# Reordered software pipeline of the attention phase: key normalisation moved from GpSimd to VectorE, and per-batch steps resequenced on all four compute engines

A Trainium2 kernel in raw Bass, reviewed for correctness before it was run.

## The reference

~~~python
import numpy as np
import jax
import jax.numpy as jnp
def _softmax(x, axis=-1):
    return jax.nn.softmax(x, axis=axis)
def _gelu(x):
    return jax.nn.gelu(x, approximate=True)
def _silu(x):
    return jax.nn.silu(x)
def _sigmoid(x):
    return jax.nn.sigmoid(x)
def _layernorm(x, axis=-1, eps=1e-05):
    m = jnp.mean(x, axis=axis, keepdims=True)
    v = jnp.var(x, axis=axis, keepdims=True)
    return (x - m) / jnp.sqrt(v + eps)
def _scatter_add(tgt, idx, src, axis=0):
    return tgt.at[idx].add(src)
def _segment_sum(src, seg, n):
    return jax.ops.segment_sum(src, seg, n)
kernel_name = 'mk_adaln_d1_jaxref_r8_25ebad'
def setup_inputs(seed: int=0):
    np.random.seed(seed)
    _w = jnp.asarray
    def _L0_attn_setup():
        import jax, jax.numpy as jnp
        import numpy as np
        B, S, HID = (2, 256, 256)
        H, KV, D = (8, 2, 32)
        SW = 64
        SCALAR = 256.0
        EPS = 1e-06
        THETA = 1000000.0
        SOFTCAP = 30.0
        def _layernorm_unit(x, eps=EPS):
            x = x.astype(jnp.float32)
            mu = jnp.mean(x, axis=-1, keepdims=True)
            xc = x - mu
            var = jnp.mean(xc * xc, axis=-1, keepdims=True)
            return xc * jax.lax.rsqrt(var + eps)
        def _rope_cache(seq_len, head_dim, theta):
            inv_freq = 1.0 / theta ** (jnp.arange(0, head_dim, 2, dtype=jnp.float32) / head_dim)
            pos = jnp.arange(seq_len, dtype=jnp.float32)
            freqs = pos[:, None] * inv_freq[None, :]
            emb = jnp.concatenate([freqs, freqs], axis=-1)
            return (jnp.cos(emb), jnp.sin(emb))
        def _rotate_half(x):
            x1, x2 = jnp.split(x, 2, axis=-1)
            return jnp.concatenate([-x2, x1], axis=-1)
        key = jax.random.key(seed)
        ks = jax.random.split(key, 5)
        sc = 0.02
        return {'hidden_states': jax.random.normal(ks[0], (B, S, HID), dtype=jnp.float32), 'Wq': jax.random.normal(ks[1], (H * D, HID), dtype=jnp.float32) * sc, 'Wk': jax.random.normal(ks[2], (KV * D, HID), dtype=jnp.float32) * sc, 'Wv': jax.random.normal(ks[3], (KV * D, HID), dtype=jnp.float32) * sc, 'Wo': jax.random.normal(ks[4], (HID, HID), dtype=jnp.float32) * sc}
    _L0_attn_in = _L0_attn_setup()
    def _L0_ffn_setup():
        import jax, jax.numpy as jnp
        import numpy as np
        DIM = 256
        INTER = 176
        E = 16
        TOPK = 4
        G = 4
        TOPK_G = 2
        N_SHARED = 2
        ROUTE_SCALE = 1.0
        INIT_STD = 0.02
        B, S = (1, 256)
        key = jax.random.key(seed)
        ks = jax.random.split(key, 9)
        std = INIT_STD
        x = jax.random.normal(ks[0], (B, S, DIM), jnp.float32)
        gate_w = jax.random.normal(ks[1], (E, DIM), jnp.float32) * std
        expert_bias = jnp.zeros((E,), jnp.float32)
        w1 = jax.random.normal(ks[2], (E, DIM, INTER), jnp.float32) * std
        w3 = jax.random.normal(ks[3], (E, DIM, INTER), jnp.float32) * std
        w2 = jax.random.normal(ks[4], (E, INTER, DIM), jnp.float32) * std
        sh = N_SHARED * INTER
        sw1 = jax.random.normal(ks[5], (DIM, sh), jnp.float32) * std
        sw3 = jax.random.normal(ks[6], (DIM, sh), jnp.float32) * std
        sw2 = jax.random.normal(ks[7], (sh, DIM), jnp.float32) * std
        return {'x': x, 'gate_w': gate_w, 'expert_bias': expert_bias, 'w1': w1, 'w2': w2, 'w3': w3, 'sw1': sw1, 'sw2': sw2, 'sw3': sw3}
    _L0_ffn_in = _L0_ffn_setup()
    _L0_c = _w((lambda *s: np.random.randn(*s).astype(np.float32) * 0.05)(8, 256))
    _L0_wmod = _w((lambda *s: np.random.randn(*s).astype(np.float32) * 0.05)(256, 6 * 256) * 256 ** (-0.5))
    _d = {'L0_attn_hidden_states': _L0_attn_in['hidden_states'], 'L0_attn_Wq': _L0_attn_in['Wq'], 'L0_attn_Wk': _L0_attn_in['Wk'], 'L0_attn_Wv': _L0_attn_in['Wv'], 'L0_attn_Wo': _L0_attn_in['Wo'], 'L0_ffn_gate_w': _L0_ffn_in['gate_w'], 'L0_ffn_expert_bias': _L0_ffn_in['expert_bias'], 'L0_ffn_w1': _L0_ffn_in['w1'], 'L0_ffn_w2': _L0_ffn_in['w2'], 'L0_ffn_w3': _L0_ffn_in['w3'], 'L0_ffn_sw1': _L0_ffn_in['sw1'], 'L0_ffn_sw2': _L0_ffn_in['sw2'], 'L0_ffn_sw3': _L0_ffn_in['sw3'], 'L0_c': _L0_c, 'L0_wmod': _L0_wmod}
    _x0 = _d['L0_attn_hidden_states']
    _d['L0_attn_hidden_states'] = jax.random.normal(jax.random.fold_in(jax.random.key(seed), 1), (8, 256, 256), dtype=_x0.dtype)
    del _x0
    return _d
def reference(L0_attn_hidden_states, L0_attn_Wq, L0_attn_Wk, L0_attn_Wv, L0_attn_Wo, L0_ffn_gate_w, L0_ffn_expert_bias, L0_ffn_w1, L0_ffn_w2, L0_ffn_w3, L0_ffn_sw1, L0_ffn_sw2, L0_ffn_sw3, L0_c, L0_wmod):
    def _L0_attn_ref(hidden_states, Wq, Wk, Wv, Wo):
        import jax, jax.numpy as jnp
        import numpy as np
        B, S, HID = (2, 256, 256)
        H, KV, D = (8, 2, 32)
        SW = 64
        SCALAR = 256.0
        EPS = 1e-06
        THETA = 1000000.0
        SOFTCAP = 30.0
        def _layernorm_unit(x, eps=EPS):
            x = x.astype(jnp.float32)
            mu = jnp.mean(x, axis=-1, keepdims=True)
            xc = x - mu
            var = jnp.mean(xc * xc, axis=-1, keepdims=True)
            return xc * jax.lax.rsqrt(var + eps)
        def _rope_cache(seq_len, head_dim, theta):
            inv_freq = 1.0 / theta ** (jnp.arange(0, head_dim, 2, dtype=jnp.float32) / head_dim)
            pos = jnp.arange(seq_len, dtype=jnp.float32)
            freqs = pos[:, None] * inv_freq[None, :]
            emb = jnp.concatenate([freqs, freqs], axis=-1)
            return (jnp.cos(emb), jnp.sin(emb))
        def _rotate_half(x):
            x1, x2 = jnp.split(x, 2, axis=-1)
            return jnp.concatenate([-x2, x1], axis=-1)
        b, s, _ = hidden_states.shape
        q = jnp.einsum('bsh,oh->bso', hidden_states, Wq).reshape(b, s, H, D).transpose(0, 2, 1, 3)
        k = jnp.einsum('bsh,oh->bso', hidden_states, Wk).reshape(b, s, KV, D).transpose(0, 2, 1, 3)
        v = jnp.einsum('bsh,oh->bso', hidden_states, Wv).reshape(b, s, KV, D).transpose(0, 2, 1, 3)
        cos, sin = _rope_cache(s, D, THETA)
        cos = cos[None, None]
        sin = sin[None, None]
        q = q * cos + _rotate_half(q) * sin
        k = k * cos + _rotate_half(k) * sin
        q = _layernorm_unit(q) * SCALAR
        k = _layernorm_unit(k)
        v = _layernorm_unit(v)
        rep = H // KV
        k = jnp.repeat(k, rep, axis=1)
        v = jnp.repeat(v, rep, axis=1)
        scores = jnp.einsum('bhqd,bhkd->bhqk', q, k) / jnp.sqrt(jnp.float32(D))
        i = jnp.arange(s)[:, None]
        j = jnp.arange(s)[None, :]
        allowed = (j <= i) & (j > i - SW)
        mask = jnp.where(allowed, 0.0, -jnp.inf).astype(scores.dtype)
        scores = scores + mask
        scores = jnp.tanh(scores / SOFTCAP) * SOFTCAP
        probs = jax.nn.softmax(scores.astype(jnp.float32), axis=-1).astype(v.dtype)
        out = jnp.einsum('bhqk,bhkd->bhqd', probs, v)
        out = out.transpose(0, 2, 1, 3).reshape(b, s, H * D)
        return jnp.einsum('bso,ho->bsh', out, Wo)
    def _L0_ffn_ref(x, gate_w, expert_bias, w1, w2, w3, sw1, sw2, sw3):
        import jax, jax.numpy as jnp
        import numpy as np
        DIM = 256
        INTER = 176
        E = 16
        TOPK = 4
        G = 4
        TOPK_G = 2
        N_SHARED = 2
        ROUTE_SCALE = 1.0
        INIT_STD = 0.02
        B, S = (1, 256)
        b, s, d = x.shape
        T = b * s
        xf = x.reshape(T, d)
        scores = jax.nn.sigmoid(xf @ gate_w.T)
        original_scores = scores
        scores = scores + expert_bias
        sg = scores.reshape(T, G, E // G)
        group_scores = sg.max(axis=-1)
        _, gidx = jax.lax.top_k(group_scores, TOPK_G)
        gmask = jnp.zeros((T, G), bool).at[jnp.arange(T)[:, None], gidx].set(True)
        masked = jnp.where(gmask[:, :, None], sg, -jnp.inf).reshape(T, E)
        _, idx = jax.lax.top_k(masked, TOPK)
        w = jnp.take_along_axis(original_scores, idx, axis=1)
        w = w / jnp.sum(w, axis=-1, keepdims=True)
        w = w * ROUTE_SCALE
        cw = jnp.zeros((T, E), x.dtype).at[jnp.arange(T)[:, None], idx].add(w)
        h = jax.nn.silu(jnp.einsum('td,edh->teh', xf, w1)) * jnp.einsum('td,edh->teh', xf, w3)
        y = jnp.einsum('teh,ehd,te->td', h, w2, cw)
        z = jax.nn.silu(xf @ sw1) * (xf @ sw3) @ sw2
        return (y + z).reshape(b, s, d)
    x = L0_attn_hidden_states
    mod = (_silu(L0_c) @ L0_wmod).reshape(L0_c.shape[0], 6, 1, -1)
    sa, ca, ga, sb, cb, gb = (mod[:, 0], mod[:, 1], mod[:, 2], mod[:, 3], mod[:, 4], mod[:, 5])
    ga = (2 * (ga >= 0) - 1) * jnp.maximum(jnp.abs(ga), 0.25)
    gb = (2 * (gb >= 0) - 1) * jnp.maximum(jnp.abs(gb), 0.25)
    h = _layernorm(x, axis=-1) * (1 + ca) + sa
    x = x + ga * _L0_attn_ref(h, L0_attn_Wq, L0_attn_Wk, L0_attn_Wv, L0_attn_Wo)
    h = _layernorm(x, axis=-1) * (1 + cb) + sb
    x = x + gb * _L0_ffn_ref(h, L0_ffn_gate_w, L0_ffn_expert_bias, L0_ffn_w1, L0_ffn_w2, L0_ffn_w3, L0_ffn_sw1, L0_ffn_sw2, L0_ffn_sw3)
    return x
_drawn_inputs = setup_inputs
def setup_inputs(seed=0):
    import zlib
    import numpy as np
    out = dict(_drawn_inputs(seed))
    spreads = {'L0_ffn_expert_bias': (0.0, 0.8)}
    factors = {'L0_attn_Wq': 3.422,
     'L0_attn_Wk': 3.396,
     'L0_attn_Wv': 2.682,
     'L0_attn_Wo': 2.671,
     'L0_ffn_gate_w': 8.0,
     'L0_ffn_w1': 8.0,
     'L0_ffn_w2': 8.0,
     'L0_ffn_w3': 8.0,
     'L0_ffn_sw1': 8.0,
     'L0_ffn_sw2': 8.0,
     'L0_ffn_sw3': 8.0}
    for name, (base, spread) in spreads.items():
        noise = np.random.default_rng([zlib.crc32(name.encode()), seed]).standard_normal(out[name].shape)
        drawn = base * np.exp(spread * noise) if base else spread * noise
        out[name] = jnp.asarray(drawn.astype(out[name].dtype))
    for name, factor in factors.items():
        out[name] = (out[name] * factor).astype(out[name].dtype)
    return out
~~~

## The kernel before

This version passed the check below.

Parts that the change does not touch are left out, as marked.

~~~python
from contextlib import ExitStack
import numpy as np
import concourse.bass as bass
from concourse import mybir
ALU = mybir.AluOpType
ACT = mybir.ActivationFunctionType
AX = mybir.AxisListType
F32 = mybir.dt.float32
F32R = mybir.dt.float32r
BF16 = mybir.dt.bfloat16
U32 = mybir.dt.uint32
P = 128
B, S, HID = 8, 256, 256
QT = S // P
NT = B * QT
KC = HID // P
H, KV, D = 8, 2, 32
REP = H // KV
QKV = (H + 2 * KV) * D
NG = H + 2 * KV
WINDOW = 64
SOFTCAP = 30.0
Q_SCALE = 256.0
THETA = 1000000.0
SCORE_TO_TANH = Q_SCALE / float(np.sqrt(np.float32(D))) / SOFTCAP
MASKED_P = float(np.exp(np.float32(-SOFTCAP)))
LN_EPS, QK_EPS = 1e-5, 1e-6
E, INTER, TOPK, G, TOPK_G = 16, 176, 4, 4, 2
EG = E // G
SHARED = 2
NE = E + SHARED
HA = 112
HB = INTER - HA
HW = INTER + HB
GE = 3
SLOTS = 2 * GE
NG_E = NE // GE
UNITS = GE * NT
FAR = 1e30
K1, K0, SC = 128, 192, 320
PC = 384
# ... lines 42 to 58 left out
def build(nc, a, out):
    with ExitStack() as whole:
        def sb(name, shape, dt=F32, ctx=whole):
            return ctx.enter_context(nc.sbuf_tensor(name, shape, dt))
        mod_rows = nc.dram_tensor("mod_rows", [B, 4, HID], F32, kind="Internal").ap()
# ... lines 64 to 69 left out
        w = named({
# ... lines 71 to 81 left out
            "raw_in": whole.enter_context(nc.semaphore("w_raw_in")),
            "high_done": whole.enter_context(nc.semaphore("w_high_done")),
            "low_done": whole.enter_context(nc.semaphore("w_low_done")),
# ... lines 85 to 112 left out
def attention(nc, a, mod_rows, x1, h2h, h2l, gate_t, ident, w):
    with ExitStack() as ctx:
        def sb(name, shape, dt=F32):
            return ctx.enter_context(nc.sbuf_tensor(name, shape, dt))
        def sem(name):
            return ctx.enter_context(nc.semaphore(name))
# ... lines 119 to 178 left out
        sc_ps = ctx.enter_context(nc.psum_tensor("sc_ps", [P, REP, 512], F32))
        tp = ctx.enter_context(nc.psum_tensor("tp", [P, KC, S], F32))
        qkv_ps = ctx.enter_context(nc.psum_tensor("qkv_ps", [P, QT, 512], F32))
        pv = ctx.enter_context(nc.psum_tensor("pv", [P, 512], F32))
# ... lines 183 to 203 left out
        def _(sp):
# ... lines 205 to 215 left out
            load_expert(sp, a, w, 0)
            sp.dma_start(ident[:], a["ident"]).then_inc(s.w_in, 16)
            sp.dma_start(wqkv[:], a["wqkv"]).then_inc(s.w_in, 16)
            sp.dma_start(rope[:], a["rope"]).then_inc(s.w_in, 16)
# ... lines 220 to 234 left out
        def _(pool):
# ... lines 236 to 238 left out
            pool.memset(w.tick_src[:], 0.0).then_inc(s.pool_consts, 1)
            def first_rstd(b):
                pool.wait_ge(s.var_eps, b + 1)
                pool.tensor_tensor(rstd[:], veps[:], minus_half[:, 0:QT], ALU.pow).then_inc(s.rstd_done, 1)
            def rotate_sin(b):
                pool.wait_ge(s.qkv_done, b + 1)
                after(pool, s.rot_done, b)
                half = D // 2
                for t in range(QT):
                    src = qkv[:, t, 0:(H + KV) * D].rearrange("p (g d) -> p g d", d=D)
                    dst = rsin[:, t].rearrange("p (g d) -> p g d", d=D)
                    for lo, frm in ((0, half), (half, 0)):
                        tab = rope[:, 1, t, lo:lo + half].unsqueeze(1).to_broadcast([P, H + KV, half])
                        pool.tensor_tensor(dst[:, :, lo:lo + half], src[:, :, frm:frm + half], tab, ALU.mult).then_inc(s.rsin_done, 1)
            def group_rstd(b):
                pool.wait_ge(s.rn_eps, b + 1)
                pool.tensor_tensor(rn[:], meansq[:], minus_half[:], ALU.pow).then_inc(s.rn_done, 1)
            def normed_kv(b, p):
                after(pool, s.k_t, b)
                after(pool, s.pv_mm, 2 * b - 2)
                pool.wait_ge(s.rn_done, b + 1)
                for t in range(QT):
                    pool.tensor_tensor(
                        v[:, p, t, :, 0:D], qkv[:, t, (H + KV) * D:].rearrange("p (g d) -> p g d", d=D),
                        rn[:, t * NG + H + KV:(t + 1) * NG].unsqueeze(2).to_broadcast([P, KV, D]), ALU.mult).then_inc(s.v_done, 1)
                for t in range(QT):
                    for c in range(KV):
                        pool.tensor_scalar(kn[:, t, c], qkv[:, t, (H + c) * D:(H + c + 1) * D].unsqueeze(1).to_broadcast([P, REP, D]),
                                           rn[:, t * NG + H + c:t * NG + H + c + 1], None, ALU.mult).then_inc(s.k_done, 1)
            def modulate(b, p):
                pool.wait_ge(s.xhat2_done, (b + 1) * QT)
                pool.tensor_tensor(scaled2[:], xhat2[:], mod[:, p, 2:3].to_broadcast([P, QT, HID]), ALU.mult).then_inc(s.scaled2_done, 1)
                pool.wait_ge(s.scaled2_done, b + 1)
                after(pool, s.h2_t, b)
                pool.tensor_tensor(h2b[:], scaled2[:], mod[:, p, 1:2].to_broadcast([P, QT, HID]), ALU.add).then_inc(s.h2_done, 1)
            def step(b, p, lead=False, here=False, lag=False):
                if lead and isinstance(b, int) and b < 0:
                    pool.wait_ge(s.pool_consts, 4)
                    first_rstd(0)
                    pool.wait_ge(s.cols_mm, 1)
                    pool.wait_ge(s.rows_mm, 1)
                    pool.memset(probs[:, :, :, SC:PC], MASKED_P).then_inc(s.probs_set, 1)
                    pool.wait_ge(s.w_in, 64)
                if lead:
                    rotate_sin(b + 1)
                    group_rstd(b + 1)
                if lag:
                    pool.wait_ge(s.var2_eps, b)
                    pool.tensor_tensor(rstd2[:], veps2[:], minus_half[:, 0:QT], ALU.pow).then_inc(s.rstd2_done, 1)
                if lead:
                    normed_kv(b + 1, 1 - p)
                if lag:
                    modulate(b - 1, 1 - p)
                if lead and not (isinstance(b, int) and b == B - 2):
                    first_rstd(b + 2)
                if lag:
                    pool.wait_ge(s.h2t_done, b)
                    pool.wait_ge(s.h2h_done, b)
                    high, low = (x[:, bass.ds(b - 1, 1)].rearrange("p o c q -> p (o c q)") for x in (h2h, h2l))
                    pool.tensor_tensor(low, h2t[:].rearrange("p c q -> p (c q)"), high.bitcast(F32), ALU.subtract).then_inc(s.h2l_done, 1)
                if here and not (isinstance(b, int) and b >= SLOTS):
                    split_expert(pool, w, b, b)
            batches(pool, step)
        @block.scalar
        def _(act):
            act.wait_ge(s.c_in, 16)
            act.activation(ct_tanh[:], ct[:], ACT.Tanh, scale=0.5).then_inc(s.ct_tanh_done, 1)
            act.wait_ge(s.rows_mm, 1)
            act.activation(rows[:].rearrange("b r h -> b (r h)")[:, 0:512], sc_ps[0:B, 0, :], ACT.Copy).then_inc(s.rows_copied, 1)
            act.activation(rows[:].rearrange("b r h -> b (r h)")[:, 512:1024], sc_ps[0:B, 1, :], ACT.Copy).then_inc(s.rows_copied, 1)
            act.wait_ge(s.w_in, 64)
            act.activation(wqkvh[:], wqkv[:], ACT.Copy).then_inc(s.wqkvh_done, 1)
            act.activation(mask[:], mask_f[:], ACT.Copy).then_inc(s.mask_set, 1)
            act.activation(ident_b[:], ident[:], ACT.Copy).then_inc(s.mask_set, 1)
            act.wait_ge(s.wo_in, 32)
            act.activation(woh[:], wo[:], ACT.Copy).then_inc(s.woh_done, 1)
            act.wait_ge(s.cols_done, 2)
            def modulated(b):
# ... lines 317 to 323 left out
            def copy_qkv(b):
                act.wait_ge(s.qkv_mm, b + 1)
                after(act, s.q_done, b)
                after(act, s.k_done, b * QT * KV)
                after(act, s.v_done, b * QT)
                act.activation(qkv[:], qkv_ps[:, :, 0:QKV], ACT.Copy).then_inc(s.qkv_done, 1)
            def square(b):
                act.wait_ge(s.centered, b + 1)
                after(act, s.sumsq_done, b)
                act.activation(squares[:], qkv[:], ACT.Square).then_inc(s.squared, 1)
            def copy_qkt(b, p):
                after(act, s.scores_mm, 2 * b - 2)
                act.wait_ge(s.q_t, b + 1)
                act.activation(qt[:, p], tp[:], ACT.Copy).then_inc(s.qt_done, 1)
                act.wait_ge(s.k_t, b + 1)
                act.activation(kt[:, p].rearrange("p g q -> p (g q)"), qkv_ps[:, 0, :], ACT.Copy).then_inc(s.kt_done, 1)
            def cap(b, g):
                n = b * 2 + g
                act.wait_ge(s.scores_mm, n + 1)
                after(act, s.probs_done, n)
                act.activation(capped[:], sc_ps[:, :, 0:SC], ACT.Tanh, scale=SCORE_TO_TANH).then_inc(s.tanh_done, 1)
            def exps(b, g):
                n = b * 2 + g
                act.wait_ge(s.tanh_done, n + 1)
                act.wait_ge(s.pool_consts, 4)
                act.wait_ge(s.probs_set, 1)
                after(act, s.pv_mm, 2 * b)
                act.activation(probs[:, g, :, 0:SC], capped[:], ACT.Exp, scale=SOFTCAP).then_inc(s.probs_done, 1)
            def step(b, p, lead=False, here=False, lag=False):
                if lead:
                    modulated(b + 1)
                if here:
                    cap(b, 0)
                if lag:
                    act.wait_ge(s.attn_t, b)
                    after(act, s.wo_mm, b - 1)
                    act.activation(oth[:], tp[:], ACT.Copy).then_inc(s.oth_done, 1)
                if lead:
                    copy_qkv(b + 1)
                if here:
                    exps(b, 0)
                    cap(b, 1)
                if lead:
                    square(b + 1)
                if here:
                    exps(b, 1)
                if lag:
                    act.wait_ge(s.h2_t, b)
                    after(act, s.logits_mm, b - 1)
                    after(act, s.h2l_done, b - 1)
                    act.activation(h2t[:], tp[:], ACT.Copy).then_inc(s.h2t_done, 1)
                    act.activation(h2h[:, bass.ds(b - 1, 1)].rearrange("p o c q -> p (o c q)"), tp[:].rearrange("p c q -> p (c q)"),
                                   ACT.Copy).then_inc(s.h2h_done, 1)
                    act.wait_ge(s.logits_mm, b)
                    act.activation(gate_t[:, bass.ds(b * 2 - 2, QT)], pv[:, 0:QT * E].rearrange("p (t e) -> p t e", e=E),
                                   ACT.Tanh, scale=0.5).then_inc(s.gate_done, 1)
                if lead:
                    copy_qkt(b + 1, 1 - p)
            batches(act, step)
        @block.vector
        def _(dve):
            def gate_dve():
                dve.memset(tick[:], 0.0)
            dve.wait_ge(s.ct_tanh_done, 1)
            dve.tensor_scalar(ct_tanh[:], ct_tanh[:], 0.5, 0.5, ALU.mult, ALU.add).then_inc(s.consts_set, 1)
            dve.wait_ge(s.consts_set, 1)
            dve.tensor_tensor(ct_silu[:], ct_tanh[:], ct[:], ALU.mult).then_inc(s.ct_silu_done, 1)
            dve.wait_ge(s.cols_mm, 1)
            cols = pv[:, 0:4 * B].rearrange("p (m b) -> p m b", b=B)
            dve.tensor_copy(mod_cols[:, 0:2], cols[:, 0:2]).then_inc(s.cols_done, 1)
            dve.tensor_scalar(mod_cols[:, 2:4], cols[:, 2:4], 1.0, None, ALU.add).then_inc(s.cols_done, 1)
            dve.wait_ge(s.rows_copied, 2)
            dve.tensor_scalar(rows[:, 2], rows[:, 2], 1.0, None, ALU.add).then_inc(s.rows_done, 1)
            gates = rows[:, 0:4:3]
            dve.tensor_scalar(rows_neg[:], gates, -1.0, None, ALU.mult).then_inc(s.rows_neg_done, 1)
            dve.tensor_scalar(rows_sign[:], gates, 0.0, None, ALU.is_ge).then_inc(s.rows_sign_done, 1)
            dve.wait_ge(s.rows_neg_done, 1)
            dve.tensor_tensor(rows_neg[:], rows_neg[:], gates, ALU.max).then_inc(s.rows_neg_done, 1)
            dve.wait_ge(s.rows_sign_done, 1)
            dve.tensor_scalar(rows_sign[:], rows_sign[:], 2.0, -1.0, ALU.mult, ALU.add).then_inc(s.rows_sign_done, 1)
            dve.wait_ge(s.rows_neg_done, 2)
            dve.wait_ge(s.rows_sign_done, 2)
            dve.scalar_tensor_tensor(out=gates, in0=rows_neg[:], scalar=0.25, in1=rows_sign[:], op0=ALU.max, op1=ALU.mult).then_inc(s.rows_done, 1)
            dve.wait_ge(s.wqkvh_done, 1)
            dve.tensor_tensor(wqkvl[:], wqkv[:], wqkvh[:].bitcast(F32), ALU.subtract).then_inc(s.wqkvl_done, 1)
            dve.wait_ge(s.woh_done, 1)
            dve.tensor_tensor(wol[:], wo[:], woh[:].bitcast(F32), ALU.subtract).then_inc(s.wol_done, 1)
            def layernorm1(b):
                if isinstance(b, int):
                    if b % 2 == 0:
# ... lines 414 to 425 left out
                dve.wait_ge(s.mv_done, 2 * b + 2)
                dve.tensor_scalar(veps[:], mv[:, :, 1], LN_EPS, None, ALU.add).then_inc(s.var_eps, 1)
                after(dve, s.xhat_t, b)
                dve.wait_ge(s.rstd_done, b + 1)
                for t in range(QT):
                    dve.tensor_scalar(xhat[:, t], x1[:, bass.ds(b * 2 + t, 1)].rearrange("p o h -> p (o h)"), mv[:, t, 0:1], rstd[:, t:t + 1],
                                      ALU.subtract, ALU.mult).then_inc(s.xhat_done, 1)
            def rotate_cos(b):
                dve.wait_ge(s.qkv_done, b + 1)
                for t in range(QT):
                    tab = rope[:, 0, t].unsqueeze(1).to_broadcast([P, H + KV, D])
                    dve.tensor_tensor(rcos[:, t].rearrange("p (g d) -> p g d", d=D), qkv[:, t, 0:(H + KV) * D].rearrange("p (g d) -> p g d", d=D),
                                      tab, ALU.mult).then_inc(s.rcos_done, 1)
            groups = qkv[:].rearrange("p t (g d) -> p (t g) d", d=D)
            def centre(b):
                dve.wait_ge(s.rcos_done, (b + 1) * QT)
                dve.wait_ge(s.rsin_done, (b + 1) * 2 * QT)
                dve.tensor_tensor(qkv[:, :, 0:(H + KV) * D], rcos[:], rsin[:], ALU.add).then_inc(s.rot_done, 1)
                dve.wait_ge(s.rot_done, b + 1)
                dve.tensor_reduce(sums[:], groups, AX.X, ALU.add).then_inc(s.sums_done, 1)
                dve.wait_ge(s.sums_done, b + 1)
                dve.scalar_tensor_tensor(out=groups, in0=sums[:].unsqueeze(2).to_broadcast([P, QT * NG, D]), scalar=-1.0 / D, in1=groups,
                                         op0=ALU.mult, op1=ALU.add).then_inc(s.centered, 1)
            def mean_square(b):
                dve.wait_ge(s.squared, b + 1)
                dve.tensor_reduce(sumsq[:], squares[:].rearrange("p t (g d) -> p (t g) d", d=D), AX.X, ALU.add).then_inc(s.sumsq_done, 1)
                dve.wait_ge(s.sumsq_done, b + 1)
                dve.tensor_scalar(meansq[:], sumsq[:], 1.0 / D, QK_EPS, ALU.mult, ALU.add).then_inc(s.rn_eps, 1)
            def normed_q(b):
                dve.wait_ge(s.rn_done, b + 1)
                after(dve, s.q_t, b)
                dve.tensor_tensor(qn[:].rearrange("p t (g d) -> p t g d", d=D), qkv[:, :, 0:H * D].rearrange("p t (g d) -> p t g d", d=D),
                                  rn[:].rearrange("p (t g) -> p t g", g=NG)[:, :, 0:H].unsqueeze(3).to_broadcast([P, QT, H, D]),
                                  ALU.mult).then_inc(s.q_done, 1)
            def normalise(b, g):
                n = b * 2 + g
                dve.wait_ge(s.pv_mm, n + 1)
                o = pv[:, 0:QT * REP * (D + 1)].rearrange("p (t h d) -> p t h d", t=QT, h=REP)
                after(dve, s.attn_done, n)
                dve.reciprocal(rden[:].unsqueeze(3), o[:, :, :, D:D + 1]).then_inc(s.rden_done, 1)
                if g == 0:
                    after(dve, s.attn_t, b)
                dve.wait_ge(s.rden_done, n + 1)
                dve.tensor_tensor(attn[:, :, g * REP * D:(g + 1) * REP * D].rearrange("p t (h d) -> p t h d", d=D), o[:, :, :, 0:D],
                                  rden[:].unsqueeze(3).to_broadcast([P, QT, REP, D]), ALU.mult).then_inc(s.attn_done, 1)
            def residual(b, p):
                dve.wait_ge(s.wo_mm, b + 1)
                dve.wait_ge(mod_in[p], 8 * (b - p) + 16)
                dve.tensor_tensor(gated[:], qkv_ps[:, 1].rearrange("p (t h) -> p t h", t=QT), mod[:, p, 0:1].to_broadcast([P, QT, HID]), ALU.mult)\
                    .then_inc(s.gated_done, 1)
                dve.wait_ge(s.gated_done, b + 1)
                x1_b = x1[:, bass.ds(b * 2, QT)]
                dve.tensor_tensor(x1_b, gated[:], x1_b, ALU.add).then_inc(s.x1_done, 1)
            def layernorm2(b):
# ... lines 480 to 487 left out
                dve.wait_ge(s.mv2_done, 2 * b + 2)
                dve.tensor_scalar(veps2[:], mv2[:, :, 1], LN_EPS, None, ALU.add).then_inc(s.var2_eps, 1)
            def normed2(b):
                after(dve, s.scaled2_done, b)
                dve.wait_ge(s.rstd2_done, b + 1)
                for t in range(QT):
                    dve.tensor_scalar(xhat2[:, t], x1[:, bass.ds(b * 2 + t, 1)].rearrange("p o h -> p (o h)"), mv2[:, t, 0:1], rstd2[:, t:t + 1],
                                      ALU.subtract, ALU.mult).then_inc(s.xhat2_done, 1)
            def step(b, p, lead=False, here=False, lag=False):
                if lead:
                    if isinstance(b, int) and b < 0:
                        layernorm1(0)
                    dve.wait_ge(s.ht_done, (b + 2) * KC)
                    dve.wait_ge(s.hth_done, (b + 2) * KC)
                    after(dve, s.qkv_mm, b + 1)
                    dve.tensor_tensor(htl[:], ht[:], hth[:].bitcast(F32), ALU.subtract).then_inc(s.htl_done, 1)
                if lag:
                    dve.wait_ge(s.oth_done, b)
                    after(dve, s.wo_mm, b - 1)
                    dve.tensor_tensor(otl[:], tp[:], oth[:].bitcast(F32), ALU.subtract).then_inc(s.otl_done, 1)
                if lead:
                    rotate_cos(b + 1)
                if here:
                    normalise(b, 0)
                if lead:
                    centre(b + 1)
                if lag:
                    residual(b - 1, 1 - p)
                    layernorm2(b - 1)
                if lead:
                    mean_square(b + 1)
                if lag:
                    normed2(b - 1)
                if lead:
                    normed_q(b + 1)
                if here:
                    normalise(b, 1)
                if lead and not (isinstance(b, int) and b == B - 2):
                    layernorm1(b + 2)
            batches(dve, step)
        @block.tensor
        def _(pe):
            pe.wait_ge(s.ct_silu_done, 1)
            pe.wait_ge(s.wmod_in, 16)
            for m in range(4):
                for k in range(KC):
                    mm = pe.matmul(pv[:, m * B:(m + 1) * B], wmod[:, k, m * P:(m + 1) * P], ct_silu[:, k], start=(k == 0), stop=(k == KC - 1))
            mm.then_inc(s.cols_mm, 1)
            for m in range(2):
                for k in range(KC):
                    mm = pe.matmul(sc_ps[0:B, m], ct_silu[:, k], wmod[:, k, 512 + m * 512:1024 + m * 512], start=(k == 0), stop=(k == KC - 1))
            mm.then_inc(s.rows_mm, 1)
            def split3(out_ap, xh, xl, wh, wl):
                n = len(xh)
                for k in range(n):
                    pe.matmul(out_ap, xh[k], wh[k], start=(k == 0), stop=False)
                    pe.matmul(out_ap, xh[k], wl[k], start=False, stop=False)
                    mm = pe.matmul(out_ap, xl[k], wh[k], start=False, stop=(k == n - 1))
                return mm
            def turn_xhat(b):
                pe.wait_ge(s.xhat_done, (b + 1) * QT)
                if isinstance(b, int) and b == 0:
                    pe.wait_ge(s.w_in, 64)
                else:
                    pe.wait_ge(s.qt_done, b)
                for t in range(QT):
                    for c in range(KC):
                        mm = pe.transpose(tp[:, c, t * P:(t + 1) * P], xhat[:, t, c * P:(c + 1) * P], ident[:])
                mm.then_inc(s.xhat_t, 1)
            def project(b):
                pe.wait_ge(s.htl_done, b + 1)
                pe.wait_ge(s.hth_done, (b + 1) * KC)
                if isinstance(b, int) and b == 0:
                    pe.wait_ge(s.wqkvl_done, 1)
                else:
                    pe.wait_ge(s.kt_done, b)
                    after(pe, s.gated_done, b - 2)
                for t in range(QT):
                    mm = split3(qkv_ps[:, t, 0:QKV], [hth[:, c, t * P:(t + 1) * P] for c in range(KC)], [htl[:, c, t * P:(t + 1) * P] for c in range(KC)],
                                [wqkvh[:, c] for c in range(KC)], [wqkvl[:, c] for c in range(KC)])
                mm.then_inc(s.qkv_mm, 1)
            def turn_qk(b, lag):
                pe.wait_ge(s.q_done, b + 1)
                pe.wait_ge(s.ht_done, (b + 1) * KC)
                pe.wait_ge(s.hth_done, (b + 1) * KC)
                if lag:
                    pe.wait_ge(s.h2t_done, b - 1)
                    pe.wait_ge(s.h2h_done, b - 1)
                for t in range(QT):
                    for c in range(KV):
                        mm = pe.transpose(tp[:, c, t * P:(t + 1) * P], qn[:, t, c * P:(c + 1) * P], ident[:])
                mm.then_inc(s.q_t, 1)
                pe.wait_ge(s.k_done, (b + 1) * QT * KV)
                pe.wait_ge(s.qkv_done, b + 1)
                for t in range(QT):
                    for c in range(KV):
                        mm = pe.transpose(qkv_ps[:, 0, c * S + t * P:c * S + (t + 1) * P], kn[:, t, c].rearrange("p r d -> p (r d)"), ident[:])
                mm.then_inc(s.k_t, 1)
            def scores(b, p, g):
                n = b * 2 + g
                if g == 0:
                    pe.wait_ge(s.qt_done, b + 1)
                    pe.wait_ge(s.kt_done, b + 1)
                if isinstance(b, int) and n == 0:
                    pe.wait_ge(s.rows_copied, 2)
                else:
                    pe.wait_ge(s.tanh_done, n)
                pe.wait_ge(s.mask_set, 2)
                for j in range(REP):
                    pe.matmul(sc_ps[:, j, 0:SC], ident_b[:], mask[:], start=True, stop=False, skip_group_check=True)
                for j in range(REP):
                    r = slice(j * D, (j + 1) * D)
                    pe.matmul(sc_ps[:, j, 0:K1], kt[r, p, g, P:S], qt[r, p, g, P:S], start=False, stop=False, skip_group_check=True, tile_position=(j * D, 0))
                for j in range(REP):
                    r = slice(j * D, (j + 1) * D)
                    mm = pe.matmul(sc_ps[:, j, K1:SC], kt[r, p, g, 0:P], qt[r, p, g, 0:K0], start=False, stop=True, skip_group_check=True, tile_position=(j * D, 0))
                mm.then_inc(s.scores_mm, 1)
            def weigh(b, p, g):
                n = b * 2 + g
                o = pv[:, 0:QT * REP * (D + 1)].rearrange("p (t h d) -> p t h d", t=QT, h=REP)
                pe.wait_ge(s.probs_done, n + 1)
                pe.wait_ge(s.pool_consts, 4)
# ... lines 610 to 620 left out
                for j in range(REP):
                    pe.matmul(o[:, 1, j], probs[:, g, j, 2 * P:3 * P], v[:, p, 0, g], start=True, stop=False, skip_group_check=True)
                    mm = pe.matmul(o[:, 1, j], probs[:, g, j, 0:P], v[:, p, 1, g], start=False, stop=True, skip_group_check=True)
                mm.then_inc(s.pv_mm, 1)
            def step(b, p, lead=False, here=False, lag=False):
                if lead:
# ... lines 627 to 631 left out
                if lag:
# ... lines 633 to 640 left out
                    for t in range(QT):
                        for c in range(KC):
                            mm = pe.transpose(tp[:, c, t * P:(t + 1) * P], attn[:, t, c * P:(c + 1) * P], ident[:])
                    mm.then_inc(s.attn_t, 1)
                if here:
                    weigh(b, p, 0)
                if lag:
                    pe.wait_ge(s.otl_done, b)
                    pe.wait_ge(s.oth_done, b)
                    pe.wait_ge(s.wol_done, 1)
                    if lead:
                        pe.wait_ge(s.qkv_done, b + 2)
                    else:
                        after(pe, s.gated_done, b - 1)
                    for t in range(QT):
                        mm = split3(qkv_ps[:, 1, t * HID:(t + 1) * HID], [oth[:, c, t * P:(t + 1) * P] for c in range(KC)],
                                    [otl[:, c, t * P:(t + 1) * P] for c in range(KC)], [woh[:, c] for c in range(KC)], [wol[:, c] for c in range(KC)])
                    mm.then_inc(s.wo_mm, 1)
                if here:
                    scores(b, p, 1)
                    weigh(b, p, 1)
                if lag:
                    pe.wait_ge(s.h2_done, b)
                    pe.wait_ge(s.otl_done, b)
                    for t in range(QT):
                        for c in range(KC):
                            mm = pe.transpose(tp[:, c, t * P:(t + 1) * P], h2b[:, t, c * P:(c + 1) * P], ident[:])
                    mm.then_inc(s.h2_t, 1)
                    pe.wait_ge(s.h2t_done, b)
                    if here:
                        pe.wait_ge(s.attn_done, 2 * b + 2)
                    else:
                        pe.wait_ge(s.gate_done, b - 1)
                    for t in range(QT):
                        for c in range(KC):
                            mm = pe.matmul(pv[:, t * E:(t + 1) * E], h2t[:, c, t * P:(t + 1) * P], wgate[:, c], start=(c == 0), stop=(c == KC - 1))
                    mm.then_inc(s.logits_mm, 1)
                if lead:
                    turn_qk(b + 1, lag)
            batches(pe, step)
def routing(nc, a, gate_t, cw):
    with ExitStack() as ctx:
        def sb(name, shape, dt=F32):
            return ctx.enter_context(nc.sbuf_tensor(name, shape, dt))
        bias = sb("bias", [P, E])
        lower = sb("lower", [P, G, G])
        iota = sb("iota", [P, E])
        sig = sb("sig", [P, NT, E])
        biased = sb("biased", [P, NT, E])
        gmax = sb("gmax", [P, NT, G])
        g_gt = sb("g_gt", [P, NT, G, G])
# ... lines 692 to 701 left out
        s = named({n: ctx.enter_context(nc.semaphore("r_" + n)) for n in
# ... lines 703 to 710 left out
        def _(dve):
            dve.wait_ge(s.small_in, 48)
            n_gate = [P, NT, G, G]
            dve.tensor_scalar(sig[:], gate_t[:], 0.5, 0.5, ALU.mult, ALU.add).then_inc(s.sig, 1)
            dve.wait_ge(s.sig, 1)
            dve.tensor_tensor(biased[:], sig[:], bias[:].unsqueeze(1).to_broadcast([P, NT, E]), ALU.add).then_inc(s.biased, 1)
            dve.wait_ge(s.biased, 1)
            dve.tensor_reduce(gmax[:], biased[:].rearrange("p t (g k) -> p t g k", g=G), AX.X, ALU.max).then_inc(s.gmax, 1)
# ... lines 719 to 722 left out
            dve.wait_ge(s.geq, 1)
            dve.tensor_tensor(g_eq[:], g_eq[:], lower[:].unsqueeze(1).to_broadcast(n_gate), ALU.mult).then_inc(s.geqm, 1)
            dve.wait_ge(s.geqm, 1)
            dve.wait_ge(s.ggt, 1)
# ... lines 727 to 729 left out
            dve.wait_ge(s.rank, 1)
            dve.tensor_scalar(gfar[:], rank[:], float(TOPK_G), -FAR, ALU.is_ge, ALU.mult).then_inc(s.gfar, 1)
            dve.tensor_scalar(rank[:], rank[:], float(TOPK_G), None, ALU.is_lt).then_inc(s.gfar, 1)
            dve.wait_ge(s.gfar, 2)
            spread = lambda g: g[:].unsqueeze(3).to_broadcast([P, NT, G, EG])
            b4 = biased[:].rearrange("p t (g k) -> p t g k", g=G)
            dve.tensor_tensor(b4, b4, spread(rank), ALU.mult).then_inc(s.maskg, 1)
            dve.wait_ge(s.maskg, 1)
            dve.tensor_tensor(b4, b4, spread(gfar), ALU.add).then_inc(s.masked, 1)
# ... lines 739 to 752 left out
            dve.wait_ge(s.picked, 1)
            dve.tensor_tensor(wsel[:], picked[:], sig[:], ALU.mult).then_inc(s.wsel, 1)
            dve.wait_ge(s.wsel, 1)
            dve.tensor_reduce(wsum[:], wsel[:], AX.X, ALU.add).then_inc(s.wsum, 1)
            dve.wait_ge(s.wsum, 1)
            dve.reciprocal(wsum[:], wsum[:]).then_inc(s.wsum, 1)
            dve.wait_ge(s.wsum, 2)
            dve.tensor_tensor(cw[:, :, 0:E], wsel[:], wsum[:].unsqueeze(2).to_broadcast([P, NT, E]), ALU.mult).then_inc(s.cw, 1)
            dve.memset(cw[:, :, E:NE], 1.0).then_inc(s.cw, 1)
            dve.wait_ge(s.cw, 2)
def ffn(nc, a, out, mod_rows, x1, h2h, h2l, cw, w, ident):
    with ExitStack() as ctx:
        def sb(name, shape, dt=F32):
            return ctx.enter_context(nc.sbuf_tensor(name, shape, dt))
        def sem(name):
            return ctx.enter_context(nc.semaphore(name))
# ... lines 769 to 774 left out
        up = ctx.enter_context(nc.psum_tensor("up", [P, 4, 512], F32))
        ht_ps = ctx.enter_context(nc.psum_tensor("ht_ps", [P, 2, 512], F32))
        y_ps = ctx.enter_context(nc.psum_tensor("y_ps", [P, 2, 512], F32))
# ... lines 778 to 780 left out
        PAIR = 2 * UNITS
        def stream(eng, step, lag):
            for k in range(PAIR):
                step(0, k)
# ... lines 785 to 797 left out
        def _(sp):
            for b in range(B):
                sp.dma_start(mod[:, b], mod_rows[b:b + 1, 3].to_broadcast([P, HID])).then_inc(s.mod_in, 16)
            with sp.Fori(SLOTS + 1, NE) as e:
                load_expert(sp, a, w, e)
# ... lines 803 to 807 left out
        def _(pool):
# ... lines 809 to 814 left out
            for b in range(B):
                y_b = y[:, b * QT:(b + 1) * QT]
                pool.wait_ge(s.summed, (NG_E - 1) * NT + (b + 1) * QT)
                pool.tensor_tensor(y_b, y_b, mod[:, b:b + 1].to_broadcast([P, QT, HID]), ALU.mult).then_inc(s.yg, 1)
                pool.wait_ge(s.yg, b + 1)
                pool.tensor_tensor(y_b, y_b, x1[:, b * QT:(b + 1) * QT], ALU.add).then_inc(s.yo, 1)
        @block.scalar
        def _(act):
# ... lines 823 to 827 left out
            def high(i, k):
                n = unit(i, k)
                act.wait_ge(s.ht, n + 1)
                after(act, s.down, n - 1)
                act.activation(hth[:, k % 2].rearrange("p c q -> p (c q)"), ht_ps[:, k % 2, 0:2 * P], ACT.Copy).then_inc(s.hth, 1)
            def step(i, k):
                if there(i, k):
# ... lines 835 to 839 left out
        def _(dve):
            def hidden(i, k):
# ... lines 842 to 846 left out
                dve.scalar_tensor_tensor(out=hid[:, k % 4, 0:INTER], in0=silu[:, k % 2], scalar=weight,
                                         in1=up[:, k % 4, INTER:2 * INTER], op0=ALU.mult, op1=ALU.mult).then_inc(s.hid, 1)
                dve.wait_ge(s.hid, n + 1)
                dve.tensor_copy(hid[:, k % 4, INTER:HW], hid[:, k % 4, HA:INTER]).then_inc(s.dup, 1)
# ... lines 851 to 873 left out
        def _(pe):
            def up_mm(i, k):
# ... lines 876 to 882 left out
                for c in range(KC):
# ... lines 884 to 886 left out
                    mm = pe.matmul(o, xl, w.w13h[:, slot, c], start=False, stop=(c == KC - 1))
                mm.then_inc(s.up, 1)
            def turn(i, k):
                n = unit(i, k)
                pe.wait_ge(s.dup, n + 1)
                after(pe, s.htl, n - 1)
                pe.transpose(ht_ps[:, k % 2, 0:P], hid[:, k % 4, 0:P], ident[:])
                pe.transpose(ht_ps[:, k % 2, P:2 * P], hid[:, k % 4, HA:HW], ident[:]).then_inc(s.ht, 1)
            def down_mm(i, k):
                n = unit(i, k)
# ... lines 897 to 937 left out
def kernel(**inputs):
# ... lines 939 to 942 left out
    for name, x in lay_out(inputs).items():
        x = np.ascontiguousarray(x)
        arrays[f"in_{name}"] = x
        args[name] = nc.dram_tensor(f"in_{name}", x.shape, mybir.dt.from_np(x.dtype), kind="ExternalInput").ap()
    out = nc.dram_tensor("out", (NT, P, HID), F32, kind="ExternalOutput").ap()
# ... lines 948 to 951 left out
~~~

## The change

The change shortens the critical path of one pipelined attention step. Work for the next batch (centring, mean square, the following batch's first layernorm) is issued earlier on VectorE. Key normalisation leaves GpSimd, which now does only values there. The key transpose and copy go ahead of the query ones, and both go ahead of the gate logits, so the next batch's scores can start sooner.

~~~diff
--- before.py
+++ after.py
@@ -252,20 +252,15 @@
                         pool.tensor_tensor(dst[:, :, lo:lo + half], src[:, :, frm:frm + half], tab, ALU.mult).then_inc(s.rsin_done, 1)
             def group_rstd(b):
                 pool.wait_ge(s.rn_eps, b + 1)
                 pool.tensor_tensor(rn[:], meansq[:], minus_half[:], ALU.pow).then_inc(s.rn_done, 1)
-            def normed_kv(b, p):
-                after(pool, s.k_t, b)
+            def normed_v(b, p):
                 after(pool, s.pv_mm, 2 * b - 2)
                 pool.wait_ge(s.rn_done, b + 1)
                 for t in range(QT):
                     pool.tensor_tensor(
                         v[:, p, t, :, 0:D], qkv[:, t, (H + KV) * D:].rearrange("p (g d) -> p g d", d=D),
                         rn[:, t * NG + H + KV:(t + 1) * NG].unsqueeze(2).to_broadcast([P, KV, D]), ALU.mult).then_inc(s.v_done, 1)
-                for t in range(QT):
-                    for c in range(KV):
-                        pool.tensor_scalar(kn[:, t, c], qkv[:, t, (H + c) * D:(H + c + 1) * D].unsqueeze(1).to_broadcast([P, REP, D]),
-                                           rn[:, t * NG + H + c:t * NG + H + c + 1], None, ALU.mult).then_inc(s.k_done, 1)
             def modulate(b, p):
                 pool.wait_ge(s.xhat2_done, (b + 1) * QT)
                 pool.tensor_tensor(scaled2[:], xhat2[:], mod[:, p, 2:3].to_broadcast([P, QT, HID]), ALU.mult).then_inc(s.scaled2_done, 1)
                 pool.wait_ge(s.scaled2_done, b + 1)
@@ -280,18 +275,17 @@
                     pool.memset(probs[:, :, :, SC:PC], MASKED_P).then_inc(s.probs_set, 1)
                     pool.wait_ge(s.w_in, 64)
                 if lead:
                     rotate_sin(b + 1)
+                    if not (isinstance(b, int) and b == B - 2):
+                        first_rstd(b + 2)
                     group_rstd(b + 1)
+                    normed_v(b + 1, 1 - p)
                 if lag:
                     pool.wait_ge(s.var2_eps, b)
                     pool.tensor_tensor(rstd2[:], veps2[:], minus_half[:, 0:QT], ALU.pow).then_inc(s.rstd2_done, 1)
-                if lead:
-                    normed_kv(b + 1, 1 - p)
                 if lag:
                     modulate(b - 1, 1 - p)
-                if lead and not (isinstance(b, int) and b == B - 2):
-                    first_rstd(b + 2)
                 if lag:
                     pool.wait_ge(s.h2t_done, b)
                     pool.wait_ge(s.h2h_done, b)
                     high, low = (x[:, bass.ds(b - 1, 1)].rearrange("p o c q -> p (o c q)") for x in (h2h, h2l))
@@ -332,12 +326,12 @@
                 after(act, s.sumsq_done, b)
                 act.activation(squares[:], qkv[:], ACT.Square).then_inc(s.squared, 1)
             def copy_qkt(b, p):
                 after(act, s.scores_mm, 2 * b - 2)
+                act.wait_ge(s.k_t, b + 1)
+                act.activation(kt[:, p].rearrange("p g q -> p (g q)"), qkv_ps[:, 0, :], ACT.Copy).then_inc(s.kt_done, 1)
                 act.wait_ge(s.q_t, b + 1)
                 act.activation(qt[:, p], tp[:], ACT.Copy).then_inc(s.qt_done, 1)
-                act.wait_ge(s.k_t, b + 1)
-                act.activation(kt[:, p].rearrange("p g q -> p (g q)"), qkv_ps[:, 0, :], ACT.Copy).then_inc(s.kt_done, 1)
             def cap(b, g):
                 n = b * 2 + g
                 act.wait_ge(s.scores_mm, n + 1)
                 after(act, s.probs_done, n)
@@ -361,25 +355,26 @@
                 if lead:
                     copy_qkv(b + 1)
                 if here:
                     exps(b, 0)
-                    cap(b, 1)
                 if lead:
                     square(b + 1)
                 if here:
+                    cap(b, 1)
                     exps(b, 1)
                 if lag:
                     act.wait_ge(s.h2_t, b)
                     after(act, s.logits_mm, b - 1)
                     after(act, s.h2l_done, b - 1)
                     act.activation(h2t[:], tp[:], ACT.Copy).then_inc(s.h2t_done, 1)
                     act.activation(h2h[:, bass.ds(b - 1, 1)].rearrange("p o c q -> p (o c q)"), tp[:].rearrange("p c q -> p (c q)"),
                                    ACT.Copy).then_inc(s.h2h_done, 1)
+                if lead:
+                    copy_qkt(b + 1, 1 - p)
+                if lag:
                     act.wait_ge(s.logits_mm, b)
                     act.activation(gate_t[:, bass.ds(b * 2 - 2, QT)], pv[:, 0:QT * E].rearrange("p (t e) -> p t e", e=E),
                                    ACT.Tanh, scale=0.5).then_inc(s.gate_done, 1)
-                if lead:
-                    copy_qkt(b + 1, 1 - p)
             batches(act, step)
         @block.vector
         def _(dve):
             def gate_dve():
@@ -456,8 +451,14 @@
                 after(dve, s.q_t, b)
                 dve.tensor_tensor(qn[:].rearrange("p t (g d) -> p t g d", d=D), qkv[:, :, 0:H * D].rearrange("p t (g d) -> p t g d", d=D),
                                   rn[:].rearrange("p (t g) -> p t g", g=NG)[:, :, 0:H].unsqueeze(3).to_broadcast([P, QT, H, D]),
                                   ALU.mult).then_inc(s.q_done, 1)
+            def normed_k(b):
+                after(dve, s.k_t, b)
+                for t in range(QT):
+                    for c in range(KV):
+                        dve.tensor_scalar(kn[:, t, c], qkv[:, t, (H + c) * D:(H + c + 1) * D].unsqueeze(1).to_broadcast([P, REP, D]),
+                                          rn[:, t * NG + H + c:t * NG + H + c + 1], None, ALU.mult).then_inc(s.k_done, 1)
             def normalise(b, g):
                 n = b * 2 + g
                 dve.wait_ge(s.pv_mm, n + 1)
                 o = pv[:, 0:QT * REP * (D + 1)].rearrange("p (t h d) -> p t h d", t=QT, h=REP)
@@ -506,25 +507,24 @@
                     after(dve, s.wo_mm, b - 1)
                     dve.tensor_tensor(otl[:], tp[:], oth[:].bitcast(F32), ALU.subtract).then_inc(s.otl_done, 1)
                 if lead:
                     rotate_cos(b + 1)
+                    centre(b + 1)
+                    if not (isinstance(b, int) and b == B - 2):
+                        layernorm1(b + 2)
+                    mean_square(b + 1)
                 if here:
                     normalise(b, 0)
-                if lead:
-                    centre(b + 1)
                 if lag:
                     residual(b - 1, 1 - p)
                     layernorm2(b - 1)
                 if lead:
-                    mean_square(b + 1)
+                    normed_q(b + 1)
+                    normed_k(b + 1)
                 if lag:
                     normed2(b - 1)
-                if lead:
-                    normed_q(b + 1)
                 if here:
                     normalise(b, 1)
-                if lead and not (isinstance(b, int) and b == B - 2):
-                    layernorm1(b + 2)
             batches(dve, step)
         @block.tensor
         def _(pe):
             pe.wait_ge(s.ct_silu_done, 1)
@@ -566,8 +566,14 @@
                     mm = split3(qkv_ps[:, t, 0:QKV], [hth[:, c, t * P:(t + 1) * P] for c in range(KC)], [htl[:, c, t * P:(t + 1) * P] for c in range(KC)],
                                 [wqkvh[:, c] for c in range(KC)], [wqkvl[:, c] for c in range(KC)])
                 mm.then_inc(s.qkv_mm, 1)
             def turn_qk(b, lag):
+                pe.wait_ge(s.k_done, (b + 1) * QT * KV)
+                pe.wait_ge(s.qkv_done, b + 1)
+                for t in range(QT):
+                    for c in range(KV):
+                        mm = pe.transpose(qkv_ps[:, 0, c * S + t * P:c * S + (t + 1) * P], kn[:, t, c].rearrange("p r d -> p (r d)"), ident[:])
+                mm.then_inc(s.k_t, 1)
                 pe.wait_ge(s.q_done, b + 1)
                 pe.wait_ge(s.ht_done, (b + 1) * KC)
                 pe.wait_ge(s.hth_done, (b + 1) * KC)
                 if lag:
@@ -576,14 +582,8 @@
                 for t in range(QT):
                     for c in range(KV):
                         mm = pe.transpose(tp[:, c, t * P:(t + 1) * P], qn[:, t, c * P:(c + 1) * P], ident[:])
                 mm.then_inc(s.q_t, 1)
-                pe.wait_ge(s.k_done, (b + 1) * QT * KV)
-                pe.wait_ge(s.qkv_done, b + 1)
-                for t in range(QT):
-                    for c in range(KV):
-                        mm = pe.transpose(qkv_ps[:, 0, c * S + t * P:c * S + (t + 1) * P], kn[:, t, c].rearrange("p r d -> p (r d)"), ident[:])
-                mm.then_inc(s.k_t, 1)
             def scores(b, p, g):
                 n = b * 2 + g
                 if g == 0:
                     pe.wait_ge(s.qt_done, b + 1)
@@ -665,8 +665,11 @@
                     for t in range(QT):
                         for c in range(KC):
                             mm = pe.transpose(tp[:, c, t * P:(t + 1) * P], h2b[:, t, c * P:(c + 1) * P], ident[:])
                     mm.then_inc(s.h2_t, 1)
+                if lead:
+                    turn_qk(b + 1, lag)
+                if lag:
                     pe.wait_ge(s.h2t_done, b)
                     if here:
                         pe.wait_ge(s.attn_done, 2 * b + 2)
                     else:
@@ -674,10 +677,8 @@
                     for t in range(QT):
                         for c in range(KC):
                             mm = pe.matmul(pv[:, t * E:(t + 1) * E], h2t[:, c, t * P:(t + 1) * P], wgate[:, c], start=(c == 0), stop=(c == KC - 1))
                     mm.then_inc(s.logits_mm, 1)
-                if lead:
-                    turn_qk(b + 1, lag)
             batches(pe, step)
 def routing(nc, a, gate_t, cw):
     with ExitStack() as ctx:
         def sb(name, shape, dt=F32):
~~~

## The check

The check is the build for the chip, then a run in the instruction-level simulator with its race detector on. The run must end, and the outputs must be finite and agree with the reference within bounds. The ways it can end:

A. it passes
B. a data race: two accesses to the same memory (SBUF, PSUM or DRAM) that nothing orders, a PSUM bank conflict among them
C. a semaphore race: a wait that different increments can meet, or an increment or clear that is not ordered with a wait and can change what the wait sees
D. deadlock or hang: instructions wait on each other for ever, whether the build finds the cycle, the simulator stops, or the run times out
E. NaN or inf turns up in an output or on the way
F. wrong values: finite, but they differ from the reference by more than the check allows
G. a read of memory that was never written or still holds another tile's data, or an access out of bounds
H. the build refuses the kernel: no space, an operand or instruction that the hardware rules do not allow, or a check of the builder such as low-precision accumulation
I. the chip stops the program with an error

## The review, before the run

Notation: step `b` leads batch b+1, works on batch b and lags batch b-1.

**Deadlock, the first risk of a reorder.** The new order in the reordered part of a full step on each engine is as follows.
- DVE: htl, otl, rotate_cos, centre(b+1), layernorm1(b+2), mean_square(b+1), normalise(b,0), residual, layernorm2, normed_q, normed_k, normed2, normalise(b,1).
- Pool: rotate_sin(b+1), first_rstd(b+2), group_rstd(b+1), normed_v, rstd2(b-1), modulate, h2l. Its `var_eps`, `rn_eps`, `var2_eps` waits follow DVE's order.
- ACT: copy_qkv, exps(b,0), square(b+1), cap(b,1), exps(b,1), h2t/h2h, kt, qt, gate.
  - `square` needs `centered`, which DVE now produces before `normalise(b,0)`.
  - `exps(b,0)` needs `pv_mm >= 2b`, from the previous step.
- PE: h2 transposes, k transposes, q transposes, logits. This matches ACT's order h2t, kt, qt, gate.
  - The logits wait `attn_done >= 2b+2` needs `normalise(b,1)`, whose own wait on another engine is only for `weigh(b,1)`.

No edge points backwards. Step -1 runs layernorm1(0), htl(0), centre(0), layernorm1(1), mean_square(0), and Pool runs first_rstd(0), rotate_sin(0), first_rstd(1), group_rstd(0). Both `B - 2` guards match. Steps B-1 and B have no lead and keep their old order.

**kn.** The writer is now DVE and the reader is PE. `after(dve, s.k_t, b)` guards the overwrite. Four increments per batch meet `(b + 1) * QT * KV` = 4(b+1). Pool no longer increments `k_done`, so it still has one source.

**rn.** `normed_k` has no `rn_done` wait of its own, but it directly follows `normed_q` on DVE, which has one. Pool overwrites `rn` only after `rn_eps`. That passes through `qkv_done`, and `copy_qkv` waits on `q_done`, `k_done` and `v_done`.

**qkv.** The same three waits protect it from the next copy. DVE's read after its own centring is ordered through `centered`, `squared`, `rn_eps` and `rn_done`.

**v.** Dropping the `k_t` wait from Pool loses nothing, since `after(pool, s.pv_mm, 2 * b - 2)` covers the two-deep buffer. PE's `v_done` wait would lie in lines not shown. Even without it, `copy_qkv(b+1)` waits on `v_done` before `exps(b,0)` when there is a lead. For the last batch, Pool's later `h2_done` follows the v writes.

**rstd, veps, xhat with layernorm1 earlier.** `htl(b+1)` still precedes it and waits `ht_done >= (b+2)*KC`, which follows `xhat_t` and `xhat_done` of batch b+1. So the reads of `rstd` are over before `var_eps` rises. `xhat` has `after(dve, s.xhat_t, b)`. `veps` is free after the earlier `rstd_done` wait.

**tp, one bank.** The sequence is xhat, attn, h2, qn. The q transposes wait on `h2t_done` and `h2h_done` at `b' - 1` with b' = b+1, so at b, which is the current step's copies. The next `turn_xhat(b+2)` waits `qt_done >= b+2`, which copy_qkt(b+1) meets.

**qkv_ps.** The k transposes write bank 0 after `qkv_done >= b+2`. DVE's residual reads bank 1. `project` waits on `kt_done` and on `gated_done`, so swapping kt and qt is safe.

**pv.** Logits wait for `attn_done >= 2b+2`. The gate read now follows copy_qkt, so `qt_done` no longer implies it. The next `weigh` still waits on `probs_done`, whose Exp follows the gate on ACT.

**kt, qt.** `after(act, s.scores_mm, 2 * b - 2)` still heads both copies.

**Build and numerics.** `dve.tensor_scalar` with a `[P,1]` fp32 scalar is already used for xhat. Every operand starts at partition 0. The arithmetic is the same fp32 multiply and no allocation changes. The Trainium skill's VectorE page warns that a same-engine result used as a pointer scalar can be stale. Here `rn` comes from Pool under a semaphore, so that does not apply.

**Least trust.** The hidden half of `layernorm1` (input waits and statistics scratch) now runs before `layernorm2(b-1)`. A scratch tile or counter shared between the two would matter. The visible names (`mv`/`mv2`, `mv_done`/`mv2_done`, `veps`/`veps2`) are separate.

Chances: A 88%, B 5%, C 1%, D 3%, E 0.5%, F 1%, G 0.5%, H 0.5%, I 0.5%.

Forecast: A

## The result

The version passed the check.

## Which parts matter

Each of these was run through the same check:

- the change without its part at lines 510 to 570 (from `if here:`) of the kernel before: deadlocked ("DeadlockException: Deadlock detected! / simulate(): machine quiescent with 18 timeline(s) still parked — deadlock: /   core 0 I-10036: parked on SemWait { wait: SyncWait { sync_type: semaphore, id: 102, ant_name: Some("w_low_done"), wait_mode: sem_ge_reg, wait_value: None, wait_reg: Some("SP_tmp_81") }, receive_overhead_ns: 0 }")
- the change without its part at lines 580 to 679 (from `pe.wait_ge(s.k_done, (b + 1) * QT * KV)`) of the kernel before: failed with a data race ("PsumBankConflict: PSUM bank conflict (core 0): Activation READ(qkv_ps) and the earlier PE WRITE(qkv_ps) both use PSUM bank 5, partitions 0-31, and nothing orders them: the earlier instruction is PE instruction #40 and engine Activation is only synchronized with PE instructions through #32. Two engines may not access one 2048-byte PSUM bank within the same 32-partition quadrant at the same time, reads included and whether or not their bytes overlap (here partitions 0-127 on PE and 0-127 on Activation): the bank is one single-ported RAM per partition and t")

## Why

The change holds because the new orders of the engines still match where one engine waits for another, and because the shared buffers stayed protected by counted waits, in places together with the new code order.

**DVE order against Pool order.** Pool now runs `first_rstd(b + 2)` ahead of `group_rstd(b + 1)`. DVE correspondingly runs `layernorm1(b + 2)`, then `mean_square(b + 1)`, and `normed_q(b + 1)` only later. Pool's waits on `var_eps` and `rn_eps` are therefore met in the order in which DVE produces them.

The run without the part at lines 510 to 570 deadlocked. Counted from the hunk headers, that part holds the whole reorder of DVE's step, including the only call of `normed_k`, and the k transposes put at the head of `turn_qk`. Code order then gives a cycle in step -1:
- On Pool, `first_rstd(1)` stands before `group_rstd(0)`. On DVE, in the old order, `normed_q(0)` stands before `layernorm1(1)`.
- Pool waits in `first_rstd(1)` for `var_eps` to reach 2, and `layernorm1(1)` raises it.
- DVE waits in `normed_q(0)` for `rn_done` to reach 1, and `group_rstd(0)` raises it.

The same version also has no producer of `k_done`, and with the old k transposes deleted it has none of `k_t`, for which `copy_qkt` waits. The run does not separate these causes. The printed instruction waits on `w_low_done`, and its link to the cycle runs through lines left out.

**`qkv_ps` bank 0 and `k_t`.** `turn_qk` transposes k once per batch, and `mm.then_inc(s.k_t, 1)` is the only increment in the printed lines. `act.wait_ge(s.k_t, b + 1)` therefore means that all four k transposes are finished. `project` cannot overwrite the bank before `pe.wait_ge(s.kt_done, b)`.

The run without the part at lines 580 to 679 kept the old k transposes as well, so k was transposed before q and again after it. ACT's wait was met by the first set, so nothing ordered its read against the second set's writes to the bank, and the simulator reported a PSUM conflict.

The tool's numbers fit batch 0, if they count matmuls and transposes from 1 and the lead lines left out call `turn_xhat` and `project` once each:

| PE work | count | ends at |
|---|---|---|
| cols | 8 | 8 |
| rows | 4 | 12 |
| xhat transposes | 4 | 16 |
| projection | 12 | 28 |
| first k set | 4 | #32 |
| q | 4 | 36 |
| second k set | 4 | #40 |

**`kn` and `rn`.** `after(dve, s.k_t, b)` moved to DVE with the writer. Four increments of `k_done` per batch still meet `(b + 1) * QT * KV`. `normed_k` has no `rn_done` wait of its own and relies on `normed_q` running just before it. With the two calls swapped, the read of `rn` would lose its order against Pool (not run).

**`tp`.** The q transposes now come before the logits but still wait for `h2t_done` and `h2h_done` at `b - 1`. For the call with b + 1 these are the copies of the current step. `turn_xhat` waits on `qt_done`, which stays correct now that `kt` is copied first.

**`pv`.** The gate read moved behind `copy_qkt`, so `qt_done` no longer implies it. The next `weigh` waits on `probs_done`, raised by an Exp later in ACT's order.

The runs do not test the ACT and Pool reorders alone, nor the swap of `kt` and `qt` alone. The bodies of `layernorm1` and `batches` are partly left out or not shown.

## On a chip

The pass shows that results and ordering hold in the simulator, not that the new order is faster on a chip. The SBUF page of the Trainium skill says that a VectorE instruction with two SBUF inputs can block a GpSimd instruction that reads SBUF, and both engines issue such work in this phase. How much that costs here was not measured.

## The review in hindsight

The forecast was right. The deciding step was to write out the new order of all four engines and match Pool's waits to it: "Its `var_eps`, `rn_eps`, `var2_eps` waits follow DVE's order." The run without the DVE reorder deadlocked, and the old order breaks exactly that match, though that run also left `k_done` and `k_t` without a producer.

The check of `tp`, with the index worked out as "b' = b+1, so at b", closed the other likely fault of putting the q transposes before the logits. The remark that the gate read is no longer implied by `qt_done`, but is covered by `probs_done`, shows the right habit: a lost implied order was replaced by a named one.

There is one real gap. The review counted the increments of `k_done` but not those of `k_t`. The second run failed because the k transposes were issued twice per batch, the second set after the increment of `k_t` that already met ACT's wait. Reading the removed lines in `turn_qk` beside the added ones shows that the block was moved and not copied, and that count deserved its own line.

## What to carry to other kernels

When a software pipeline is reordered, write each engine's new order side by side and check every pair in which engine X waits for a step of Y that itself stands behind a wait for X. Moving one side of such a pair alone can close a cycle at the first trip.

When a producing block moves, confirm that its old copy is gone and count the increments per trip. A copy left behind after the increment that the consumer waits for can write the PSUM bank while the consumer reads it, and its own increment lets later waits pass early.
